# A change to a kernel

A Trainium2 kernel in raw Bass. Each change is traced through the code before it is run; then its result is given, and at the end why.

## The kernel

This version passes the check below. Parts that the changes do not touch are left out, as marked.

~~~python
from contextlib import ExitStack
import concourse.bass as bass
from concourse import mybir
ALU = mybir.AluOpType
ACT = mybir.ActivationFunctionType
AX = mybir.AxisListType
F32 = mybir.dt.float32
BF16 = mybir.dt.bfloat16
I32 = mybir.dt.int32
F16 = mybir.dt.float16
P = 128
BATCH, TOKENS, EMB = 4, 2048, 256
HEADS = 16
HDIM = EMB // HEADS
HIDDEN = 1024
TABLE = 499
EPS = 1e-5
KT = EMB // P
HT = HIDDEN // P
CHUNK = 512
TPC = CHUNK // P
CHUNKS = BATCH * TOKENS // CHUNK
CPB = TOKENS // CHUNK
NHEAD = BATCH * HEADS
# ... lines 25 to 27 left out
SROWS = PAIRS * HDIM
MROWS = SROWS + PARTS
SLOTS = 3
VCOLS = 32
STEPS = QT
HALVES = 2
AHEAD = 4
FIRST_KEY = TOKENS - CHUNK
ORDER = "0m1m2v3"
WWIDE = CHUNK + 3 * P
# ... lines 38 to 47 stand in the diff
ATT_BANK = 3
MAX_BANKS = (4, 6)
FIRST_MAX_BANKS = (4, 2)
EARLY = 7
ALL_CHUNKS = QT * CPB
ALL_UNITS = QT * HALVES
ATT_STEP, PEAK_STEP = 3, STEPS - AHEAD + 2
ATT_AT, PEAK_AT = CPB * (ATT_STEP - 1), CPB * (PEAK_STEP - 1)
def place_of(chunk):
    return chunk + (chunk >= ATT_AT) + (chunk >= PEAK_AT)
ATT_PLACE, PEAK_PLACE, FIRST_PEAK_PLACE = ATT_AT, PEAK_AT + 1, -1 - CPB
CHUNK_AT = {place_of(c): c for c in range(-CPB, ALL_CHUNKS)}
def max_bank(head, half):
    return (FIRST_MAX_BANKS if isinstance(head, int) and head == 0 else MAX_BANKS)[half]
def bank_at(place):
    return TURN_BANKS[place % 3]
def at_least(engine, sem, value):
    if isinstance(value, int) and value <= 0:
        return
    engine.wait_ge(sem, value)
def build(nc, x, wq, bq, wk, bk, wv, bv, wp, bp, table, temperature, w1, b1, w2, b2, out):
    with ExitStack() as ctx:
        def sb(name, shape, dt=F32):
            return ctx.enter_context(nc.sbuf_tensor(name, shape, dt))
        def sem(name):
            return ctx.enter_context(nc.semaphore(name))
        parts_dram = nc.dram_tensor("parts_dram", [2, PARTS, BATCH * EMB, TOKENS], BF16).ap()
        base_dram = nc.dram_tensor("base_dram", [BATCH * TOKENS, EMB], F32).ap()
        delta_dram = nc.dram_tensor("delta_dram", [2, HEADS, DELTA], F32).ap()
        ident = sb("ident", [P, P])
        ident16 = sb("ident16", [P, P], BF16)
# ... lines 79 to 91 stand in the diff
        bq_col = sb("bq_col", [P, KT])
        bk_col = sb("bk_col", [P, KT])
        b1_col = sb("b1_col", [P, HT])
        bv_row = sb("bv_row", [P, EMB])
        b2_row = sb("b2_row", [P, EMB])
        x_in = sb("x_in", [P, X_SLOTS, TPC, EMB])
        stats = sb("stats", [P, TPC, 6])
        wait_here = sb("wait_here", [P, 1])
        moments = sb("moments", [P, TPC, 2])
        std = sb("std", [P, TPC])
        rstd = sb("rstd", [P, TPC])
        eps_col = sb("eps_col", [P, 1])
# ... lines 104 to 120 stand in the diff
        base = sb("base", [P, TPC, EMB])
        stack_room = sb("stack_room", [P, 2, SLOTS, TOKENS], BF16)
        q_stack = stack_room[:, 0]
        k_stack = stack_room[:, 1]
        exps = hid[:].rearrange("p (a b) c -> p a (b c)", a=2)
        v_ones = sb("v_ones", [P, QT, VCOLS])
        bias_max = xn[:].rearrange("p t c -> p (t c)")[:, 0:WWIDE]
        bias_exp = xt[:, 0]
        peaks = sb("peaks", [P, QT, CPB])
# ... lines 130 to 134 left out
        att_t = xt_rest[:, 0]
        rden = sb("rden", [P, TPC, CPB])
        w_raw = (exps[:, 0], vo[:, NHEAD - HT:NHEAD].rearrange("p n t d -> p (n t d)"))
        signs = (k_stack[:, 0], k_stack[:, 1])
        negative = k_stack[:, 2]
        room = q_stack.rearrange("p s t -> p (s t)").bitcast(F32)
        table_in = room[:, 0:4 * HEADS].rearrange("p (t h) -> p t h", t=4)
        bp_row = room[:, EMB:2 * EMB]
        table_t = room[0:HEADS, 2 * EMB:2 * EMB + TABLE]
# ... lines 144 to 149 stand in the diff
        base_in = x_in
        ps = ctx.enter_context(nc.psum_tensor("ps", [P, 8, CHUNK], F32))
        proj_loaded = sem("proj_loaded")
        w1_loaded = sem("w1_loaded")
        w_loaded = sem("w_loaded")
        consts = sem("consts")
# ... lines 156 to 161 stand in the diff
        sign_turned = sem("sign_turned")
        sign_copied = sem("sign_copied")
        table_turned = sem("table_turned")
        table_copied = sem("table_copied")
        alpha2_copied = sem("alpha2_copied")
        delta_ok = sem("delta_ok")
        delta_stored = sem("delta_stored")
        x_loaded = sem("x_loaded")
        ln_step = sem("ln_step")
        var_ok = sem("var_ok")
        std_ok = sem("std_ok")
# ... lines 173 to 181 stand in the diff
        qkv_taken = sem("qkv_taken")
        h_ready = sem("h_ready")
        h_taken = sem("h_taken")
        y_ready = sem("y_ready")
# ... lines 186 to 229 left out
        block = ctx.enter_context(nc.Block())
        @block.sync
        def _(sp):
            def row(v):
                return bass.AP(tensor=v.tensor, offset=v.offset, ap=[[0, P], [1, v.shape[0]]])
# ... lines 235 to 249 stand in the diff
            sp.dma_start(table_in[:, 0:3], table[0:3 * P, :].rearrange("(t p) h -> p t h", p=P)).then_inc(w_loaded, 16)
            sp.dma_start(table_in[0:TABLE - 3 * P, 3], table[3 * P:TABLE, :]).then_inc(w_loaded, 16)
            sp.dma_start(b2_row[:, :], row(b2)).then_inc(w_loaded, 16)
            sp.dma_start(bp_row[:, :], row(bp)).then_inc(w_loaded, 16)
            sp.dma_start(w_raw[1].rearrange("p (t c) -> p t c", t=KT), w2.rearrange("(t p) c -> p t c", p=P)).then_inc(w_loaded, 16)
            sp.dma_start(wproj[:], weight(wp)).then_inc(w_loaded, 16)
            def load_x(c):
                sp.wait_ge(x_loaded, 16 * c)
                sp.dma_start(x_in[:, bass.ds(c % X_SLOTS, 1)], x_rows[:, bass.ds(c, 1)]).then_inc(x_loaded, 16)
            def store_parts(c):
                rows = (c // CPB) * EMB
                cols = (c % CPB) * CHUNK
                for i in range(ITEMS):
                    sp.wait_ge(split_ok, ITEMS * c + i + 1)
                    dst = parts_dram[i // KT, :, bass.ds(rows + (i % KT) * P, P), bass.ds(cols, CHUNK)]
                    sp.dma_start(dst.rearrange("a r c -> r a c"), qk_part[:, i % 2]).then_inc(part_stored[i % 2], 16)
            def store_base(c):
                sp.wait_ge(base_ok, c + 1)
                sp.dma_start(base_rows[:, bass.ds(c, 1)], base[:]).then_inc(base_stored, 16)
            def load_stack(n):
                slot = n % SLOTS
                at_least(sp, stack_loaded, 16 * 12 * n)
                at = 0
                for a in range(PARTS):
                    k = PARTS - a
                    for j in range(k):
                        sp.dma_start(q_stack[at + j * HDIM:at + (j + 1) * HDIM, bass.ds(slot, 1), :],
                                     parts_dram[0, a, bass.ds(n * HDIM, HDIM), :]).then_inc(stack_loaded, 16)
                    for j in range(k):
                        sp.dma_start(k_stack[at + j * HDIM:at + (j + 1) * HDIM, bass.ds(slot, 1), :],
                                     parts_dram[1, j, bass.ds(n * HDIM, HDIM), :]).then_inc(stack_loaded, 16)
                    at += k * HDIM
            def toeplitz(which, n, width):
                r = delta_dram[which, bass.ds(n % HEADS, 1), 0:width]
                return bass.AP(tensor=r.tensor, offset=r.offset, ap=[[1, P], [1, width]])
            def load_bias_max(n):
                if not isinstance(n, int) or n > 0:
# ... lines 287 to 303 left out
            for i in range(2):
                sp.wait_ge(part_stored[i], 16 * 2 * CPB)
# ... lines 306 to 317 left out
            def load_bias_exp(n):
                at_least(sp, scores_biased, 4 * n)
                sp.dma_start(bias_exp[:, :], toeplitz(1, n, CHUNK)).then_inc(bias_exp_loaded, 16)
            def load_peak(n):
                sp.wait_ge(peak_copied, n + 1)
                dst = q_stack[SROWS:MROWS, bass.ds(n % SLOTS, 1), :].rearrange("a s (t p) -> a (s t) p", p=P)
                sp.dma_start(dst, peak_rows[:, :]).then_inc(peak_loaded, 16)
            load_bias_max(1)
            load_peak(0)
            def head_loads(n, stack=True, peaks_too=True):
                if stack:
                    at_least(sp, scores_ready, ALL_CHUNKS * n)
# ... lines 330 to 340 left out
            def load_base(g, j):
                sp.dma_start(base_in[:, j], base_rows[:, bass.ds(g, 1)]).then_inc(base_loaded[j], 16)
            def store_out(g, j):
                sp.wait_ge(out_ok, g + 1)
                sp.dma_start(out_rows[:, bass.ds(g, 1)], base_in[:, j]).then_inc(out_stored[j], 16)
# ... lines 346 to 356 left out
        @block.tensor
        def _(pe):
            def turn_x(c):
                pe.wait_ge(xn_ok, c + 1)
                for k in range(KT):
                    at_least(pe, xt_ok, KT * c - KT + k + 1)
# ... lines 363 to 371 stand in the diff
                        at_least(pe, h_taken, HT * c - 4 + (i + 2) % 4 + 1)
# ... lines 373 to 393 stand in the diff
                        pe.wait_ge(qkv_taken, 6 * c + i - 3)
                    else:
# ... lines 396 to 404 stand in the diff
                for j in range(2):
                    at_least(pe, y_taken[j], c)
                    for t in range(2):
                        tile = 2 * j + t
                        cols = slice(tile * P, (tile + 1) * P)
                        for m in range(HT):
                            if tile == 0:
# ... lines 412 to 418 stand in the diff
                    last.then_inc(y_ready, 1)
                    if between:
                        between((2 * j + 1) * HT // 2 + HT // 2 - 1)
            def turn_signs(which, groups):
                pe.wait_ge(signs_ok, which + 1)
                for g in groups:
                    if g >= 2:
                        pe.wait_ge(sign_copied, SIGN_GROUPS * which + g - 1)
                    for j in range(TPC):
                        if not which:
                            k, t = g % KT, (g // KT) * TPC + j
                            at = (t * KT + k) * P
                        else:
                            k, t = g % KT, (g // KT) * TPC + j
                            at = (k * HT + t) * P
                        last = pe.transpose(ps[:, g % 2, :].bitcast(BF16)[:, j * P:(j + 1) * P],
                                            signs[which][:, at:at + P], ident16[:, :])
                    last.then_inc(sign_turned, 1)
            def with_signs(c, which):
                if c > 0:
                    pe.wait_ge(xt_ok, KT * (c + 1))
                    turn_signs(which, range(2))
                    qkv(c, range(2))
                else:
                    qkv(c, range(2))
                    turn_signs(which, range(2))
                    qkv(c, range(2, 4))
                turn_signs(which, range(2, SIGN_GROUPS))
                qkv(c, range(4 if c == 0 else 2, len(MADE)))
                pe.wait_ge(sign_copied, SIGN_GROUPS * (which + 1))
            first, second = range(HT // 2), range(HT // 2, HT)
            pe.wait_ge(ident_ok, 2)
            turn_x(0)
            pe.wait_ge(proj_loaded, 16 * PROJ_LOADS)
            with_signs(0, 0)
            pe.wait_ge(w_loaded, 16 * LOADS)
            for t in range(4):
                rows = P if t < 3 else TABLE - 3 * P
                last = pe.transpose(ps[0:HEADS, 7, t * P:t * P + rows], table_in[0:rows, t, :], ident[0:rows, 0:rows])
            last.then_inc(table_turned, 1)
            hidden(0, range(AHEAD_OF_TURNS))
            turn_x(1)
            hidden(0, range(AHEAD_OF_TURNS, HT))
            with_signs(1, 1)
            pe.wait_ge(table_copied, 1)
# ... lines 464 to 471 stand in the diff
            hidden(1, second)
            def chunk(c):
                qkv(c)
                ffn_out(c - 1)
# ... lines 476 to 480 left out
            qkv(CHUNKS - 1)
            ffn_out(CHUNKS - 2)
            hidden(CHUNKS - 1, range(HT))
            def unit(n, s, half):
                if s == 0 and half == 0:
                    pe.wait_ge(stack_loaded, 16 * 12 * (n + 1))
                at_least(pe, unit_done, ALL_UNITS * n + HALVES * s + half - 1)
                for j in range(2):
                    at = (2 * half + j) * CHUNK
                    bank = max_bank(n, half) + j
                    last = pe.matmul(ps[:, bank, :],
                                     q_stack[0:SROWS, bass.ds(n % SLOTS, 1), s * P:(s + 1) * P],
                                     k_stack[0:SROWS, bass.ds(n % SLOTS, 1), at:at + CHUNK], start=True, stop=True)
# ... lines 494 to 500 left out
            def bank_free(n, place):
                before = place - 3
                first, final = (isinstance(n, int) and n == k for k in (0, NHEAD - 1))
                if before == ATT_PLACE and not first:
                    pe.wait_ge(att_ok, n)
                elif before == PEAK_PLACE and not final:
                    pe.wait_ge(peak_copied, n + 2)
                elif before == FIRST_PEAK_PLACE and first:
                    pe.wait_ge(peak_copied, 1)
                else:
                    if before in (ATT_PLACE, PEAK_PLACE):
                        before -= 3
                    if before >= -CPB:
                        pe.wait_ge(exp_done, ALL_CHUNKS * n + CPB + CHUNK_AT[before] + 1)
# ... lines 515 to 538 left out
            def times_v(n, kt):
                pe.wait_ge(exp_done, ALL_CHUNKS * n + CPB * (kt + 1))
# ... lines 541 to 589 left out
            def turn_o(g, i):
                pe.wait_ge(o_copied, g + 1)
                for k in range(KT):
                    at_least(pe, ot_ok[k], g - 1)
                    for t in range(TPC):
                        last = pe.transpose(ps[:, 2 * i + k, t * P:(t + 1) * P], o_in[i][:, t, k * P:(k + 1) * P],
                                            ident[:, :])
                    last.then_inc(o_turned, 1)
            def project(g, i):
                for k in range(KT):
                    pe.wait_ge(ot_ok[k], g + 1)
                at_least(pe, out_ok, g - 1)
                for j in range(2):
                    for t in range(2):
                        for k in range(KT):
                            tile = 2 * j + t
                            last = pe.matmul(ps[:, 4 + 2 * i + j, t * EMB:(t + 1) * EMB],
# ... lines 607 to 609 left out
            def pair(r, more=True):
# ... lines 611 to 616 left out
            pair(0)
            with pe.Fori(1, CHUNKS // 2 - 1) as r:
                pair(r)
            pair(CHUNKS // 2 - 1, more=False)
        @block.scalar
        def _(act):
            def turned_signs(which, groups=range(SIGN_GROUPS)):
                for g in groups:
                    act.wait_ge(sign_turned, SIGN_GROUPS * which + g + 1)
                    src = ps[:, g % 2, :].bitcast(BF16)[:, 0:CHUNK]
# ... lines 627 to 644 stand in the diff
                act.activation(std[:, :], moments[:, :, 1], ACT.Sqrt, bias=eps_col[:, 0:1]).then_inc(std_ok, 1)
            def take_xt(c):
                at_least(act, qkv_ready, 6 * c)
                at_least(act, xt_parts_ok, KT * c)
                for k in range(KT):
                    act.wait_ge(xt_turned, KT * c + k + 1)
                    act.activation(xt[:, k, :], ps[:, k, :], ACT.Copy).then_inc(xt_ok, 1)
            def gelus(c, tiles):
                if tiles[0] == 0:
                    at_least(act, hid_parts_ok, HT * c)
                for m in tiles:
                    act.wait_ge(h_ready, HT * c + m + 1)
                    act.activation(hid[:, m, :], ps[:, 2 + (len(MADE) + m) % 4, :], ACT.Gelu,
                                   bias=b1_col[:, m:m + 1], scale=alpha1[:, m:m + 1]).then_inc(h_taken, 1)
            def parts_qk(c, items):
                for i in items:
                    s = i % 2
                    act.wait_ge(qkv_taken, 6 * c + SPLIT[i] + 1)
                    at_least(act, part_stored[s], 16 * (2 * c + i // 2))
                    act.activation(qk_part[:, s, 0, :], qk_val[:, s, :], ACT.Copy).then_inc(part1_ok, 1)
                for i in items:
                    s = i % 2
                    act.wait_ge(rest_ok, ITEMS * c + i + 1)
                    act.activation(qk_part[:, s, 1, :], qk_rest[:, s, :], ACT.Copy).then_inc(part2_ok, 1)
# ... lines 669 to 697 left out
            def exp(n, kt):
                at_least(act, pv_done, QT * n + kt - 1)
                for c in range(CPB):
                    act.wait_ge(scores_ready, ALL_CHUNKS * n + CPB * kt + c + 1)
# ... lines 702 to 706 left out
            def take_att(n):
                act.wait_ge(pv_done, QT * (n + 1))
                act.activation(att_t[:, :], ps[:, ATT_BANK, :], ACT.Copy).then_inc(att_copied, 1)
            def take_peak(n):
# ... lines 711 to 713 left out
                bank = bank_at(FIRST_PEAK_PLACE if early else PEAK_PLACE)
                act.activation(peak_rows[:, :], ps[:, bank, :].bitcast(BF16)[0:PARTS * QT, 0:P],
                               ACT.Copy).then_inc(peak_copied, 1)
# ... lines 717 to 734 left out
            def copy_o(g, i):
                at_least(act, o_turned, KT * (g - 1))
                for t in range(TPC):
                    last = act.activation(o_in[i][:, t, :].rearrange("p (h d) -> p h d", h=HEADS),
                                          vo[:, bass.ds((g // CPB) * HEADS, HEADS),
                                             bass.ds((g % CPB) * TPC + t, 1), :].rearrange("p h o d -> p h (o d)"),
                                          ACT.Copy)
# ... lines 742 to 747 left out
        @block.vector
        def _(dve):
            count = [0]
            def link(ins):
                count[0] += 1
                ins.then_inc(setup_step, 1)
                dve.wait_ge(setup_step, count[0])
            LN_STEPS = TPC + 1
            def moments_of(c):
                steps = LN_STEPS * c
                dve.wait_ge(x_loaded, 16 * (c + 1))
                slot = bass.ds(c % X_SLOTS, 1)
# ... lines 760 to 767 left out
            def layernorm(c):
                steps = LN_STEPS * c
                slot = bass.ds(c % X_SLOTS, 1)
                dve.wait_ge(std_ok, c + 1)
                dve.reciprocal(rstd[:, :], std[:, :]).then_inc(ln_step, 1)
                dve.wait_ge(ln_step, steps + TPC + 1)
                at_least(dve, xt_turned, KT * c)
                for t in range(TPC):
                    last = dve.tensor_scalar(xn[:, t, :], x_in[:, slot, t, :].rearrange("p a c -> p (a c)"),
# ... lines 777 to 792 stand in the diff
                    src = ps[:, 2 + i % 4, :]
                    if what != "v":
# ... lines 795 to 813 stand in the diff
                    pair = (m, m + 1)
                    for k in pair:
                        dve.wait_ge(h_taken, HT * c + k + 1)
                        dve.tensor_scalar(hid_high[:, k, :], hid[:, k, :], hid_inverse[:, k:k + 1], None,
# ... lines 818 to 830 stand in the diff
                    dve.wait_ge(y_ready, 2 * c + j + 1)
                    dve.tensor_tensor(base[:, 2 * j:2 * j + 2, :], ps[:, 6 + j, :].rearrange("p (t c) -> p t c", t=2),
                                      alpha2_row[:, None, :].to_broadcast([P, 2, EMB]), ALU.mult).then_inc(y_taken[j], 1)
            def sign(which):
                raw = w_raw[which]
                link(dve.tensor_scalar(negative, raw, 0.0, None, ALU.is_lt))
                dve.scalar_tensor_tensor(out=signs[which], in0=raw, scalar=0.0, in1=negative,
                                         op0=ALU.is_gt, op1=ALU.subtract).then_inc(signs_ok, 1)
            def mean(which, dst, tiles, length):
                raw = w_raw[which]
                dve.wait_ge(signs_ok, which + 1)
                link(dve.scalar_tensor_tensor(out=raw, in0=raw, scalar=-1.0, in1=raw, op0=ALU.mult, op1=ALU.max))
                link(dve.tensor_reduce(dst, raw.rearrange("p (t c) -> p t c", t=tiles), AX.X, ALU.add))
                return dve.tensor_scalar(dst, dst, 1.0 / length, None, ALU.mult)
            def hidden_scales():
                link(dve.scalar_tensor_tensor(out=hid_bound[:, :], in0=b1_col[:, :], scalar=-1.0, in1=b1_col[:, :],
# ... lines 847 to 862 stand in the diff
            dve.memset(delta_rev[:, :], 0.0)
            link(dve.memset(eps_col[:, :], EPS))
            moments_of(0)
            layernorm(0)
            dve.wait_ge(proj_loaded, 16 * PROJ_LOADS)
# ... lines 868 to 873 stand in the diff
            mean(0, alpha1[:, :], HT, EMB).then_inc(alpha1_ok, 1)
            dve.wait_ge(alpha1_ok, 1)
            hidden_scales()
            take_qkv(0, range(2, 4))
            split_xt(0)
            take_qkv(0, late)
            moments_of(1)
            layernorm(1)
# ... lines 882 to 887 stand in the diff
            dve.tensor_tensor(b2_row[:, :], b2_row[:, :], bp_row[:, :], ALU.add).then_inc(consts, 1)
            split_hid(0, range(HT // 2))
            take_qkv(1, range(2, 4))
            split_hid(0, range(HT // 2, HT))
# ... lines 892 to 898 stand in the diff
            layernorm(2)
            dve.wait_ge(table_copied, 1)
            link(dve.tensor_scalar(delta[:, 0:TABLE], table_t[:, 0:TABLE], table_t[:, TABLE - 1:TABLE],
# ... lines 902 to 923 stand in the diff
            split_hid(CHUNKS - 1)
            def units(n, s):
                if s == 0:
                    at_least(dve, peak_ok, n)
                for half in range(HALVES):
                    dve.wait_ge(unit_ready, ALL_UNITS * n + HALVES * s + half + 1)
                    bank = max_bank(n, half)
                    if s < 4 and half == 1:
                        dve.tensor_reduce(peaks[:, s, 2:3], ps[:, bank, :], AX.X, ALU.max)
# ... lines 933 to 935 left out
                        top = P * s + CHUNK - 1
                        stop = top - CHUNK
                        rev = bias_max[:, top:(stop if stop >= 0 else None):-1]
                        src = ps[:, bank + 1, :]
                        dve.tensor_tensor_reduce(out=src, in0=src, in1=rev, scale=1.0, scalar=-3.0e38,
                                                 op0=ALU.add, op1=ALU.max,
                                                 accum_out=peaks[:, s, 3:4]).then_inc(unit_done, 1)
                    else:
                        dve.tensor_reduce(peaks[:, s, 2 * half:2 * half + 2], ps[:, bank:bank + 2, :],
                                          AX.X, ALU.max).then_inc(unit_done, 1)
            def take_max(n):
                dve.wait_ge(unit_done, ALL_UNITS * (n + 1))
                at_least(dve, peak_split, n)
                dve.tensor_reduce(peak[:, :], peaks[:, :, :], AX.X, ALU.max).then_inc(peak_ok, 1)
            def bias_scores(n, kt):
# ... lines 951 to 953 left out
                dve.wait_ge(scores_ready, ALL_CHUNKS * n + CPB * kt + 1)
                width = P * (t + 1)
                bank = bank_at(place_of(CPB * (kt - 1)))
                dve.tensor_tensor(ps[:, bank, 0:width], ps[:, bank, 0:width], bias_exp[:, width - 1::-1],
                                  ALU.add).then_inc(scores_biased, 1)
            def normalise(n):
                dve.wait_ge(att_turned, n + 1)
                att = ps[:, bank_at(ATT_PLACE), :].rearrange("p (t c d) -> p t c d", t=TPC, c=CPB)
                dve.reciprocal(rden[:, :, :], att[:, :, :, HDIM]).then_inc(rden_ok, 1)
                dve.wait_ge(rden_ok, n + 1)
                dst = vo[:, bass.ds(n, 1), :, :].rearrange("p n (c t) d -> p t (n c) d", t=TPC)
# ... lines 965 to 997 left out
            def take_o(g, i):
                at_least(dve, proj_ready, 2 * (g - 1))
                for k in range(KT):
                    dve.wait_ge(o_turned, KT * g + k + 1)
                    dve.tensor_copy(o_t[i][:, k, :], ps[:, 2 * i + k, :]).then_inc(ot_ok[k], 1)
            def sum_out(g, r, i):
                dve.wait_ge(base_loaded[i], 16 * (r + 1))
                for j in range(2):
                    dve.wait_ge(proj_ready, 2 * g + j + 1)
                    dst = base_in[:, i, 2 * j:2 * j + 2, :].rearrange("p t c -> p (t c)")
                    last = dve.tensor_tensor(dst, ps[:, 4 + 2 * i + j, :], dst, ALU.add)
                last.then_inc(out_ok, 1)
            def pair(r, more=True):
# ... lines 1011 to 1021 left out
        def _(pool):
# ... lines 1023 to 1031 left out
            for m in (ident, ident16):
                pool.affine_select(out=m[:, :], in_=m[:, :], compare_op=ALU.not_equal, fill=1.0, base=0,
                                   pattern=[[-1, P]], channel_multiplier=1).then_inc(ident_ok, 1)
            def add_base(c):
# ... lines 1036 to 1038 left out
                pool.tensor_tensor(base[:], base[:], x_in[:, slot].rearrange("p a t c -> p (a t) c"),
                                   ALU.add).then_inc(base_step, 1)
                pool.wait_ge(base_step, c + 1)
                pool.tensor_tensor(base[:], base[:], b2_row[:, None, :].to_broadcast([P, TPC, EMB]),
                                   ALU.add).then_inc(base_ok, 1)
            def rests_qk(c, items):
                for i in items:
                    s = i % 2
                    pool.wait_ge(part1_ok, ITEMS * c + i + 1)
                    pool.tensor_tensor(qk_rest[:, s, :], qk_val[:, s, :], qk_part[:, s, 0, :],
                                       ALU.subtract).then_inc(rest_ok, 1)
                for i in items:
                    s = i % 2
                    pool.wait_ge(part2_ok, ITEMS * c + i + 1)
                    pool.tensor_tensor(qk_part[:, s, 2, :], qk_rest[:, s, :], qk_part[:, s, 1, :],
                                       ALU.subtract).then_inc(split_ok, 1)
# ... lines 1055 to 1062 left out
            def copy_v(n, part):
                at_least(pool, pv_done, QT * n - (8 if part == 0 else 0))
                rows = slice(8 * part, 8 * part + 8)
                convert(v_ones[:, rows, 0:HDIM],
                                 vo[:, bass.ds(n, 1), rows, :].rearrange("p n t d -> p (n t) d")).then_inc(v_copied, 1)
            def split_peak(n):
# ... lines 1069 to 1071 left out
                pool.tensor_tensor(neg_peak[:, 0, :], zeros[:, :], peak[:, :], ALU.subtract).then_inc(peak_step, 1)
# ... lines 1073 to 1075 left out
                pool.tensor_tensor(neg_peak[:, 1, :], neg_peak[:, 0, :], peak_parts[:, 0, :],
                                   ALU.subtract).then_inc(peak_step, 1)
# ... lines 1078 to 1080 left out
                pool.tensor_tensor(peak_parts[:, 2, :], neg_peak[:, 1, :], peak_parts[:, 1, :],
                                   ALU.subtract).then_inc(peak_split, 1)
# ... lines 1083 to 1086 left out
            pool.wait_ge(qkv_taken, 6 * CHUNKS)
# ... lines 1088 to 1111 left out
~~~

## The check

Each version is built for the chip and then run in the instruction-level simulator with its race detector on. The run must end, and the outputs must be finite and agree with the reference within bounds. A version can fail by a data race, a semaphore race, a deadlock, NaN or inf, wrong values, a read of memory that it has not written, or a refusal by the build. The simulator fills memory that was never written with NaN and refuses most reads of bytes that still belong to an earlier tile. The race detector takes semaphore waits and drains, with what follows from them, as order. Queue order serves between TensorE's matmuls and transposes, except in the row-tile case below; on another engine it does not order a compute instruction's write after an earlier compute instruction's read, whatever the distance. It also counts as data races, when nothing orders them, two engines on one PSUM bank and 32-partition quadrant, reads included; two matmuls from different row tiles of one tiling mode into one bank and quadrant; and two Pool instructions in which different Q7 cores both read or both write the same 16 partitions, the cores being counted from each operand's start partition. A wait on an engine's compute instruction covers its earlier compute instructions. Most reads of SBUF or PSUM bytes last written under another tensor's name are refused, padding included.

## Change 1, to the kernel above

~~~diff
--- before.py
+++ after.py
@@ -38,10 +38,11 @@
 REV = CHUNK + P - 2
 DELTA = 1024
 ITEMS = 2 * KT
-LOW = 2.0 ** 11
+X_SCALE = 2.0 ** 11
 TOP = 2.0 ** 12
 EXPONENT, ONE_TWICE = 0x7F800000, 0x7F000000
 X_SLOTS = 3
+WHOLE = 2
 MADE = [("q", 0), ("q", 1), ("v", 0), ("v", 1), ("k", 0), ("k", 1)]
 SPLIT = [i for i, (what, _) in enumerate(MADE) if what != "v"]
 TURN_BANKS = (0, 1, 2)
@@ -79,13 +80,11 @@
         scale = sb("scale", [P, 1])
         wproj = sb("wproj", [P, KT, EMB])
         vo = sb("vo", [P, NHEAD, QT, HDIM])
-        wq_sb = sb("wq_sb", [P, KT, EMB])
-        wk_sb = sb("wk_sb", [P, KT, EMB])
-        wv_sb = sb("wv_sb", [P, KT, EMB])
-        sign1 = sb("sign1", [P, KT, HIDDEN], F16)
-        sign1_low = sb("sign1_low", [P, KT, HIDDEN], F16)
+        w_qkv = sb("w_qkv", [P, 3, KT, EMB])
+        w_high = sb("w_high", [P, 3, KT, EMB], F16)
+        w_low = sb("w_low", [P, 3, KT, EMB], F16)
+        sign1 = sb("sign1", [P, KT, HIDDEN], BF16)
         sign2 = sb("sign2", [P, HT, EMB], BF16)
-        sign2_low = sb("sign2_low", [P, HT, EMB], BF16)
         alpha1 = sb("alpha1", [P, HT])
         alpha2 = sb("alpha2", [P, KT])
         alpha2_row = sb("alpha2_row", [P, EMB])
@@ -104,17 +103,20 @@
         xn = sb("xn", [P, TPC, EMB])
         xt = sb("xt", [P, KT, CHUNK])
         xt_rest = sb("xt_rest", [P, KT, CHUNK])
-        xt_high = sb("xt_high", [P, KT, CHUNK], F16)
-        xt_low = sb("xt_low", [P, KT, CHUNK], F16)
+        xt_high = sb("xt_high", [P, 2, KT, CHUNK], F16)
+        xt_low = sb("xt_low", [P, 2, KT, CHUNK], F16)
         hid = sb("hid", [P, HT, CHUNK])
         hid_high = sb("hid_high", [P, HT, CHUNK], F16)
         hid_low = sb("hid_low", [P, HT, CHUNK], F16)
         hid_bound = sb("hid_bound", [P, HT])
         hid_scale = sb("hid_scale", [P, HT])
-        hid_scale_neg = sb("hid_scale_neg", [P, HT])
-        hid_scale_low = sb("hid_scale_low", [P, HT])
         hid_inverse = sb("hid_inverse", [P, HT])
-        hid_inverse_low = sb("hid_inverse_low", [P, HT])
+        w_ends = sb("w_ends", [P, 2])
+        w_bound = sb("w_bound", [P, 1])
+        w_scale = sb("w_scale", [P, 1])
+        w_inverse = sb("w_inverse", [P, 1])
+        kv_factor = sb("kv_factor", [P, 1])
+        q_factor = sb("q_factor", [P, 1])
         qk_val = sb("qk_val", [P, 2, CHUNK])
         qk_rest = sb("qk_rest", [P, 2, CHUNK])
         qk_part = sb("qk_part", [P, 2, PARTS, CHUNK], BF16)
@@ -144,6 +146,7 @@
         delta = room[0:HEADS, DELTA:2 * DELTA]
         delta_rev = room[0:HEADS, 2 * DELTA:3 * DELTA]
         diag = base[:, 0:KT, 0:P]
+        w_diag = base[:, KT + 1, 0:P]
         all_ones = base[:, KT, 0:P]
         o_in = (xn, base)
         o_t = (xt, xt_rest)
@@ -156,6 +159,8 @@
         ident_ok = sem("ident_ok")
         setup_step = sem("setup_step")
         signs_ok = sem("signs_ok")
+        w_diag_ok = sem("w_diag_ok")
+        w_parts_ok = sem("w_parts_ok")
         alpha1_ok = sem("alpha1_ok")
         scales_ok = sem("scales_ok")
         alpha2_turned = sem("alpha2_turned")
@@ -173,9 +178,8 @@
         xn_ok = sem("xn_ok")
         xt_turned = sem("xt_turned")
         xt_ok = sem("xt_ok")
-        xt_step = sem("xt_step")
+        xt_high_ok = sem("xt_high_ok")
         xt_parts_ok = sem("xt_parts_ok")
-        hid_step = sem("hid_step")
         hid_high_ok = sem("hid_high_ok")
         hid_parts_ok = sem("hid_parts_ok")
         qkv_ready = sem("qkv_ready")
@@ -235,15 +239,15 @@
             def weight(w):
                 return w.rearrange("(t p) c -> p t c", p=P)
             sp.dma_start(x_in[:, 0], x_rows[:, 0]).then_inc(x_loaded, 16)
-            sp.dma_start(wq_sb[:], weight(wq)).then_inc(proj_loaded, 16)
+            sp.dma_start(w_qkv[:, 0], weight(wq)).then_inc(proj_loaded, 16)
             sp.dma_start(scale[:, :], row(temperature)).then_inc(proj_loaded, 16)
             sp.dma_start(bq_col[:, :], bq.rearrange("(t p) -> p t", p=P),
                          allow_slow_non_contiguous=True).then_inc(proj_loaded, 16)
             sp.dma_start(bk_col[:, :], bk.rearrange("(t p) -> p t", p=P),
                          allow_slow_non_contiguous=True).then_inc(proj_loaded, 16)
             sp.dma_start(bv_row[:, :], row(bv)).then_inc(proj_loaded, 16)
-            sp.dma_start(wv_sb[:], weight(wv)).then_inc(proj_loaded, 16)
-            sp.dma_start(wk_sb[:], weight(wk)).then_inc(proj_loaded, 16)
+            sp.dma_start(w_qkv[:, 2], weight(wv)).then_inc(proj_loaded, 16)
+            sp.dma_start(w_qkv[:, 1], weight(wk)).then_inc(proj_loaded, 16)
             sp.dma_start(b1_col[:, :], b1.rearrange("(t p) -> p t", p=P),
                          allow_slow_non_contiguous=True).then_inc(w1_loaded, 16)
             sp.dma_start(w_raw[0].rearrange("p (t c) -> p t c", t=HT), w1.rearrange("(t p) c -> p t c", p=P)).then_inc(w1_loaded, 16)
@@ -363,9 +367,16 @@
                     for t in range(TPC):
                         last = pe.transpose(ps[:, k, t * P:(t + 1) * P], xn[:, t, k * P:(k + 1) * P], ident[:, :])
                     last.then_inc(xt_turned, 1)
+            def parts_of(c):
+                return (xs[:, bass.ds(c % 2, 1)].rearrange("p a k t -> p (a k) t") for xs in (xt_high, xt_low))
             def qkv(c, items=range(len(MADE))):
-                if items[0] == 0:
+                whole = isinstance(c, int) and c < WHOLE
+                if items[0] == 0 and whole:
                     pe.wait_ge(xt_ok, KT * (c + 1))
+                elif items[0] == 0:
+                    pe.wait_ge(w_parts_ok, 1)
+                    pe.wait_ge(xt_parts_ok, KT * (c + 1))
+                high, low = parts_of(c)
                 for i in items:
                     what, j = MADE[i]
                     if i < 4:
@@ -373,21 +384,28 @@
                     else:
                         pe.wait_ge(qkv_taken, 6 * c + i - 3)
                     bank = 2 + i % 4
-                    if what != "v":
-                        w = wq_sb if what == "q" else wk_sb
-                        for k in range(KT):
-                            last = pe.matmul(ps[:, bank, :], w[:, k, j * P:(j + 1) * P], xt[:, k, :],
-                                             start=(k == 0), stop=(k == KT - 1))
+                    which = "qkv".index(what)
+                    if whole:
+                        terms = ((w_qkv, xt),)
                     else:
-                        for t in range(2):
-                            tile = 2 * j + t
-                            for k in range(KT):
-                                last = pe.matmul(ps[:, bank, t * EMB:(t + 1) * EMB], xt[:, k, tile * P:(tile + 1) * P],
-                                                 wv_sb[:, k, :], start=(k == 0), stop=(k == KT - 1))
+                        terms = ((w_high, high), (w_high, low), (w_low, high))
+                    for t in range(1 if what != "v" else 2):
+                        todo = [(k, w, xs) for k in range(KT) for w, xs in terms]
+                        for at, (k, w, xs) in enumerate(todo):
+                            start, stop = at == 0, at == len(todo) - 1
+                            if what != "v":
+                                last = pe.matmul(ps[:, bank, :], w[:, which, k, j * P:(j + 1) * P], xs[:, k, :],
+                                                 start=start, stop=stop)
+                            else:
+                                tile = 2 * j + t
+                                last = pe.matmul(ps[:, bank, t * EMB:(t + 1) * EMB],
+                                                 xs[:, k, tile * P:(tile + 1) * P], w[:, which, k, :],
+                                                 start=start, stop=stop)
                     last.then_inc(qkv_ready, 1)
             def hidden(c, tiles):
                 if tiles[0] == 0:
                     pe.wait_ge(xt_parts_ok, KT * (c + 1))
+                high, low = parts_of(c)
                 for m in tiles:
                     i = len(MADE) + m
                     if m < 4:
@@ -396,9 +414,9 @@
                         pe.wait_ge(h_taken, HT * c + m - 3)
                     for k in range(KT):
                         cols = slice(m * P, (m + 1) * P)
-                        pe.matmul(ps[:, 2 + i % 4, :], sign1[:, k, cols], xt_high[:, k, :],
+                        pe.matmul(ps[:, 2 + i % 4, :], sign1[:, k, cols], high[:, k, :],
                                   start=(k == 0), stop=False)
-                        last = pe.matmul(ps[:, 2 + i % 4, :], sign1_low[:, k, cols], xt_low[:, k, :],
+                        last = pe.matmul(ps[:, 2 + i % 4, :], sign1[:, k, cols], low[:, k, :],
                                          start=False, stop=(k == KT - 1))
                     last.then_inc(h_ready, 1)
             def ffn_out(c, between=None):
@@ -412,7 +430,7 @@
                                 pe.wait_ge(hid_parts_ok, HT * c + m + 1)
                             dst = ps[:, 6 + j, t * EMB:(t + 1) * EMB]
                             pe.matmul(dst, hid_high[:, m, cols], sign2[:, m, :], start=(m == 0), stop=False)
-                            last = pe.matmul(dst, hid_low[:, m, cols], sign2_low[:, m, :], start=False,
+                            last = pe.matmul(dst, hid_low[:, m, cols], sign2[:, m, :], start=False,
                                              stop=(m == HT - 1))
                             if between and m % 2 and (t, m) != (1, HT - 1):
                                 between(tile * HT // 2 + m // 2)
@@ -464,8 +482,9 @@
             ffn_out(0)
             pe.wait_ge(alpha2_turned, 1)
             for k in range(KT):
-                last = pe.matmul(ps[:, 0, k * P:(k + 1) * P], all_ones, diag[:, k], start=True, stop=True)
-            last.then_inc(alpha2_turned, 1)
+                pe.matmul(ps[:, 0, k * P:(k + 1) * P], all_ones, diag[:, k], start=True, stop=True)
+            pe.wait_ge(w_diag_ok, 1)
+            pe.matmul(ps[:, 0, EMB:EMB + P], all_ones, w_diag, start=True, stop=True).then_inc(alpha2_turned, 1)
             hidden(1, first)
             pe.wait_ge(alpha2_copied, 1)
             turn_x(2)
@@ -627,18 +646,14 @@
                     k, t = g % KT, (g // KT) * TPC
                     if not which:
                         cols = slice(t * P, (t + TPC) * P)
-                        act.activation(sign1_low[:, k, cols], src, ACT.Copy, scale=1.0 / LOW)
-                        dst = sign1[:, k, cols]
-                        act.activation(dst, src, ACT.Copy).then_inc(sign_copied, 1)
+                        act.activation(sign1[:, k, cols], src, ACT.Copy, scale=1.0 / X_SCALE).then_inc(sign_copied, 1)
                     else:
                         if g == 0:
                             act.wait_ge(scales_ok, 1)
                         for j in range(TPC):
                             block, m = src[:, j * P:(j + 1) * P], t + j
-                            act.activation(sign2[:, m, k * P:(k + 1) * P], block, ACT.Copy,
-                                           scale=hid_scale[:, m:m + 1])
-                            last = act.activation(sign2_low[:, m, k * P:(k + 1) * P], block, ACT.Copy,
-                                                  scale=hid_scale_low[:, m:m + 1])
+                            last = act.activation(sign2[:, m, k * P:(k + 1) * P], block, ACT.Copy,
+                                                  scale=hid_scale[:, m:m + 1])
                         last.then_inc(sign_copied, 1)
             def root(c):
                 act.wait_ge(var_ok, c + 1)
@@ -777,16 +792,18 @@
                                              moments[:, t, 0:1], rstd[:, t:t + 1], ALU.subtract, ALU.mult)
                 last.then_inc(xn_ok, 1)
             def split_xt(c):
-                at_least(dve, h_ready, HT * c)
+                at_least(dve, h_ready, HT * (c - 1))
+                high, low = (xs[:, bass.ds(c % 2, 1)].rearrange("p a k t -> p (a k) t") for xs in (xt_high, xt_low))
                 for k in range(KT):
-                    done = 2 * (KT * c + k)
                     dve.wait_ge(xt_ok, KT * c + k + 1)
-                    dve.tensor_copy(xt_high[:, k, :], xt[:, k, :]).then_inc(xt_step, 1)
-                    dve.wait_ge(xt_step, done + 1)
-                    dve.tensor_tensor(xt_rest[:, k, :], xt[:, k, :], xt_high[:, k, :], ALU.subtract).then_inc(xt_step, 1)
-                    dve.wait_ge(xt_step, done + 2)
-                    dve.tensor_scalar(xt_low[:, k, :], xt_rest[:, k, :], LOW, None, ALU.mult).then_inc(xt_parts_ok, 1)
+                    dve.tensor_scalar(high[:, k, :], xt[:, k, :], X_SCALE, None, ALU.mult).then_inc(xt_high_ok, 1)
+                for k in range(KT):
+                    dve.wait_ge(xt_high_ok, KT * c + k + 1)
+                    dve.scalar_tensor_tensor(out=low[:, k, :], in0=xt[:, k, :], scalar=X_SCALE,
+                                             in1=high[:, k, :], op0=ALU.mult,
+                                             op1=ALU.subtract).then_inc(xt_parts_ok, 1)
             def take_qkv(c, items):
+                whole = isinstance(c, int) and c < WHOLE
                 for i in items:
                     what, j = MADE[i]
                     dve.wait_ge(qkv_ready, 6 * c + i + 1)
@@ -795,19 +812,25 @@
                         at = SPLIT.index(i)
                         s = at % 2
                         at_least(dve, split_ok, ITEMS * c + at - 1)
-                        b = (bq_col if what == "q" else bk_col)[:, j:j + 1]
-                        if what == "q":
-                            dve.tensor_scalar(qk_val[:, s, :], src, b, scale[:, 0:1], ALU.add,
-                                              ALU.mult).then_inc(qkv_taken, 1)
+                        bias = (bq_col if what == "q" else bk_col)[:, j:j + 1]
+                        factor = (scale if what == "q" else None) if whole else (q_factor if what == "q" else kv_factor)
+                        if factor is None:
+                            dve.tensor_scalar(qk_val[:, s, :], src, bias, None, ALU.add).then_inc(qkv_taken, 1)
                         else:
-                            dve.tensor_scalar(qk_val[:, s, :], src, b, None, ALU.add).then_inc(qkv_taken, 1)
+                            dve.tensor_scalar(qk_val[:, s, :], src, factor[:, 0:1], bias, ALU.mult,
+                                              ALU.add).then_inc(qkv_taken, 1)
                     else:
                         for t in range(2):
                             kt = (c % CPB) * TPC + 2 * j + t
-                            last = dve.tensor_tensor(
-                                vo[:, bass.ds((c // CPB) * HEADS, HEADS), bass.ds(kt, 1), :].rearrange("p h o d -> p h (o d)"),
-                                src[:, t * EMB:(t + 1) * EMB].rearrange("p (h d) -> p h d", h=HEADS),
-                                bv_row[:, :].rearrange("p (h d) -> p h d", h=HEADS), ALU.add)
+                            dst = vo[:, bass.ds((c // CPB) * HEADS, HEADS), bass.ds(kt, 1), :].rearrange(
+                                "p h o d -> p h (o d)")
+                            made = src[:, t * EMB:(t + 1) * EMB].rearrange("p (h d) -> p h d", h=HEADS)
+                            bias = bv_row[:, :].rearrange("p (h d) -> p h d", h=HEADS)
+                            if whole:
+                                last = dve.tensor_tensor(dst, made, bias, ALU.add)
+                            else:
+                                last = dve.scalar_tensor_tensor(out=dst, in0=made, scalar=kv_factor[:, 0:1], in1=bias,
+                                                                op0=ALU.mult, op1=ALU.add)
                         last.then_inc(qkv_taken, 1)
             def split_hid(c, tiles=range(HT)):
                 for m in tiles[::2]:
@@ -818,13 +841,9 @@
                                           ALU.mult).then_inc(hid_high_ok, 1)
                     for k in pair:
                         dve.wait_ge(hid_high_ok, HT * c + k + 1)
-                        dve.scalar_tensor_tensor(out=hid[:, k, :], in0=hid_high[:, k, :],
-                                                 scalar=hid_scale_neg[:, k:k + 1], in1=hid[:, k, :],
-                                                 op0=ALU.mult, op1=ALU.add).then_inc(hid_step, 1)
-                    for k in pair:
-                        dve.wait_ge(hid_step, HT * c + k + 1)
-                        dve.tensor_scalar(hid_low[:, k, :], hid[:, k, :], hid_inverse_low[:, k:k + 1], None,
-                                          ALU.mult).then_inc(hid_parts_ok, 1)
+                        dve.scalar_tensor_tensor(out=hid_low[:, k, :], in0=hid[:, k, :],
+                                                 scalar=hid_inverse[:, k:k + 1], in1=hid_high[:, k, :],
+                                                 op0=ALU.mult, op1=ALU.subtract).then_inc(hid_parts_ok, 1)
             def take_y(c, which=range(2)):
                 at_least(dve, base_stored, 16 * c)
                 for j in which:
@@ -847,16 +866,30 @@
                                               op0=ALU.mult, op1=ALU.max))
                 link(dve.scalar_tensor_tensor(out=hid_bound[:, :], in0=alpha1[:, :], scalar=float(EMB),
                                               in1=hid_bound[:, :], op0=ALU.mult, op1=ALU.add))
-                link(dve.tensor_scalar(hid_bound[:, :], hid_bound[:, :], 2.0 ** -100, None, ALU.max))
-                link(dve.tensor_scalar(hid_scale[:, :].bitcast(I32), hid_bound[:, :].bitcast(I32), EXPONENT, None,
+                powers(hid_bound, hid_scale, hid_inverse).then_inc(scales_ok, 1)
+            def powers(bound, scale, inverse):
+                link(dve.tensor_scalar(bound[:, :], bound[:, :], 2.0 ** -100, None, ALU.max))
+                link(dve.tensor_scalar(scale[:, :].bitcast(I32), bound[:, :].bitcast(I32), EXPONENT, None,
                                        ALU.bitwise_and))
-                link(dve.tensor_scalar(hid_inverse[:, :].bitcast(I32), hid_scale[:, :].bitcast(I32), -1, ONE_TWICE,
+                link(dve.tensor_scalar(inverse[:, :].bitcast(I32), scale[:, :].bitcast(I32), -1, ONE_TWICE,
                                        ALU.mult, ALU.add))
-                link(dve.tensor_scalar(hid_scale[:, :], hid_scale[:, :], 1.0 / TOP, None, ALU.mult))
-                link(dve.tensor_scalar(hid_inverse[:, :], hid_inverse[:, :], TOP, None, ALU.mult))
-                dve.tensor_scalar(hid_scale_neg[:, :], hid_scale[:, :], -1.0, None, ALU.mult)
-                dve.tensor_scalar(hid_scale_low[:, :], hid_scale[:, :], 1.0 / LOW, None, ALU.mult)
-                dve.tensor_scalar(hid_inverse_low[:, :], hid_inverse[:, :], LOW, None, ALU.mult).then_inc(scales_ok, 1)
+                dve.tensor_scalar(scale[:, :], scale[:, :], 1.0 / TOP, None, ALU.mult)
+                return dve.tensor_scalar(inverse[:, :], inverse[:, :], TOP, None, ALU.mult)
+            def largest_w():
+                flat = w_qkv[:].rearrange("p a t c -> p (a t c)")
+                dve.tensor_reduce(w_ends[:, 0:1], flat, AX.X, ALU.max)
+                link(dve.tensor_reduce(w_ends[:, 1:2], flat, AX.X, ALU.min))
+                link(dve.scalar_tensor_tensor(out=w_bound[:, :], in0=w_ends[:, 1:2], scalar=-1.0, in1=w_ends[:, 0:1],
+                                              op0=ALU.mult, op1=ALU.max))
+                dve.tensor_scalar(w_diag, ident[:, :], w_bound[:, 0:1], None, ALU.mult).then_inc(w_diag_ok, 1)
+            def split_w():
+                link(powers(w_bound, w_scale, w_inverse))
+                link(dve.tensor_scalar(kv_factor[:, :], w_scale[:, :], 1.0 / X_SCALE, None, ALU.mult))
+                dve.tensor_tensor(q_factor[:, :], kv_factor[:, :], scale[:, :], ALU.mult)
+                whole, high, low = (w[:].rearrange("p a t c -> p (a t c)") for w in (w_qkv, w_high, w_low))
+                link(dve.tensor_scalar(high, whole, w_inverse[:, 0:1], None, ALU.mult))
+                dve.scalar_tensor_tensor(out=low, in0=whole, scalar=w_inverse[:, 0:1], in1=high,
+                                         op0=ALU.mult, op1=ALU.subtract).then_inc(w_parts_ok, 1)
             early, late = range(4), range(4, len(MADE))
             dve.memset(all_ones, 1.0)
             dve.memset(delta[:, :], 0.0)
@@ -868,6 +901,7 @@
             link(dve.tensor_scalar(scale[:, :], scale[:, :], 0.1, 10.0, ALU.max, ALU.min))
             link(dve.tensor_scalar(scale[:, :], scale[:, :], float(EMB) ** 0.5, None, ALU.mult))
             link(dve.reciprocal(scale[:, :], scale[:, :]))
+            link(dve.tensor_scalar(bq_col[:, :], bq_col[:, :], scale[:, 0:1], None, ALU.mult))
             dve.wait_ge(w1_loaded, 16 * W1_LOADS)
             sign(0)
             take_qkv(0, range(2))
@@ -882,6 +916,8 @@
             dve.wait_ge(w_loaded, 16 * LOADS)
             sign(1)
             moments_of(2)
+            dve.wait_ge(ident_ok, 2)
+            largest_w()
             take_qkv(1, range(2))
             dve.wait_ge(table_turned, 1)
             dve.tensor_copy(table_t[:, 0:TABLE], ps[0:HEADS, 7, 0:TABLE]).then_inc(table_copied, 1)
@@ -892,7 +928,6 @@
             take_qkv(1, late)
             split_xt(1)
             link(mean(1, alpha2[:, :], KT, HIDDEN))
-            dve.wait_ge(ident_ok, 2)
             for k in range(KT):
                 last = dve.tensor_scalar(diag[:, k], ident[:, :], alpha2[:, k:k + 1], None, ALU.mult)
             last.then_inc(alpha2_turned, 1)
@@ -902,22 +937,26 @@
                                    scale[0:HEADS, 0:1], ALU.subtract, ALU.mult))
             dve.tensor_copy(delta_rev[:, 0:REV + 1], delta[:, REV::-1]).then_inc(delta_ok, 1)
             dve.wait_ge(alpha2_turned, 2)
-            dve.tensor_copy(alpha2_row[:, :], ps[:, 0, 0:EMB]).then_inc(alpha2_copied, 1)
+            dve.tensor_copy(alpha2_row[:, :], ps[:, 0, 0:EMB])
+            dve.tensor_reduce(w_bound[:, :], ps[:, 0, EMB:EMB + P], AX.X, ALU.max).then_inc(alpha2_copied, 1)
             dve.wait_ge(alpha2_copied, 1)
+            split_w()
             take_y(0)
-            split_hid(1)
+            split_hid(1, range(HT // 2))
+            split_xt(2)
+            split_hid(1, range(HT // 2, HT))
             def chunk(c):
                 take_qkv(c, range(2))
                 moments_of(c + 1)
                 take_qkv(c, range(2, len(MADE)))
                 layernorm(c + 1)
-                split_xt(c)
                 take_y(c - 1)
-                split_hid(c)
+                split_hid(c, range(HT // 2))
+                split_xt(c + 1)
+                split_hid(c, range(HT // 2, HT))
             with dve.Fori(2, CHUNKS - 1) as c:
                 chunk(c)
             take_qkv(CHUNKS - 1, early)
-            split_xt(CHUNKS - 1)
             take_qkv(CHUNKS - 1, late)
             take_y(CHUNKS - 2)
             dve.memset(v_ones[:, :, HDIM:VCOLS], 1.0).then_inc(ones_ok, 1)
~~~

### Trace

1. Hunks in order.
 - Constants: `LOW` becomes `X_SCALE` (2^11); `WHOLE = 2` is new.
 - Buffers: three weights merge into `w_qkv`; `w_high`, `w_low` are new; `sign1` becomes BF16; `sign1_low` and `sign2_low` go; `xt_high`/`xt_low` get two slots; `w_*` and factor columns arrive; `w_diag` is a view of `base[:, 3]`.
 - Semaphores: `w_diag_ok`, `w_parts_ok`, `xt_high_ok` in; `xt_step`, `hid_step` out.
 - sync: weight DMA destinations.
 - PE: `qkv` uses three fp16 terms from chunk 2; `hidden`, `ffn_out` each use one sign tensor for high and low; an extra matmul goes into bank 0.
 - ACT: sign copies.
 - DVE: `split_xt`, `take_qkv`, `split_hid`, `powers`, `largest_w`, `split_w`, `bq_col` scaling, new order of splits.

2. Space. Removed: 4096 + 4096 B of low signs and 96 B of columns. Added: 2·3072 B for the weight halves, 4096 B for second slots, 28 B of columns. Net about +2 KiB. The printed large tensors (vo 65536, stack_room 24576, hid 16384, hid parts 16384, x_in 12288 and the rest) come to about 202,500 B; the unprinted ones around the peaks look small. Against about 212,992 usable bytes there is room, with the left-out lines unsummed.

3. Is `split_xt` safe on its two slots? Chunk c writes slot c%2, last read by `qkv(c-2)` and `hidden(c-2)`. `at_least(dve, h_ready, HT * (c - 1))` is reached when `hidden(c-2)` has ended. c=2 needs 8, which is hidden(0); c=15 needs 112, which is hidden(13). PE matmuls complete in order, so the earlier qkv reads are covered. DVE's own old read of `high` reached PE through `xt_parts_ok` and came back through `h_ready`. Inside a chunk, `xt_high_ok` KT*c+k+1 orders each read of `high`: chunk 2 waits for 5 and 6. The low half closes on that wait.

4. Is `xt` overwritten early? `take_xt(c)` waits `qkv_ready` 6c and `xt_parts_ok` KT*c. Both readers for chunks 0 and 1 (PE and DVE) are covered; later only DVE reads, and `xt_parts_ok` sits on its last read. Closed.

5. Could moving `split_xt` deadlock? Before the loop DVE runs split_hid(1, 0..3), split_xt(2), split_hid(1, 4..7). split_xt(2) needs xt_ok 5 and 6, hence `turn_x(2)`, which follows `alpha2_copied`, already posted, and xn_ok 3 from layernorm(2), issued earlier. ACT's take_xt(2) needs qkv_ready 12 and xt_parts_ok 4, both earlier. In chunk c, split_xt(c+1) needs layernorm(c+1), ahead of it in the same body, and hidden(c-1). The second half of split_hid(c) is needed by ffn_out(c), which PE issues after `qkv(c+1)`. PE lines 476–480 and ACT's loop are left out, but a turn for c+1 must lie in PE's loop, since nothing after it turns chunk 15. `Fori(2, CHUNKS - 1)` ends with c=14, so split_xt(15) runs there and the removed call after the loop is matched. No cycle appears in printed lines.

6. Does PE see the new operands? From c=2, qkv waits `w_parts_ok` 1 and `xt_parts_ok` KT*(c+1). `split_w()` precedes the loop, so both are met. Chunks 0 and 1 are Python ints and keep fp32; `take_qkv` tests the same condition, so factors and matmuls agree. A loop register is not an int on either side.

7. `largest_w`: `w_qkv` is whole after `proj_loaded`, and its seven load lines keep their count. Two reductions then a link; the wait on the second covers the first. w_bound is linked before `w_diag`. `ident_ok` 2 has moved up with its reader. `w_diag` occupies base[:,3,0:128]; diag uses rows 0–1 and all_ones row 2, with no overlap. PE waits `w_diag_ok`, multiplies into bank 0 columns 256–383, and `alpha2_turned` reaches 2. Does `start=True` there hurt the earlier columns? The Trainium skill's PSUM page says only bits are cleared, not data, and those groups are finished. DVE reads bank 0 after 2; PE reuses it only after `alpha2_copied`.

8. Is rewriting `w_bound` a write after an unordered read? Its reader is the w_diag op, which raised `w_diag_ok`; PE waited on it and then raised `alpha2_turned`; DVE waited for 2. The chain orders it. take_y(0) overwrites base after the same chain.

9. `powers`: the last two ops carry no inner link. In `split_w` the return is linked and covers both. In `hidden_scales` only `scales_ok` is raised, and DVE itself reads `hid_inverse` in split_hid(0). What stands between? sign(1) contains a `link`, a wait on a later DVE instruction, which covers the earlier write. ACT waits `scales_ok` before reading `hid_scale`. q_factor is followed by a link too; kv_factor has its own.

10. Removed `hid_step`: hid is no longer updated in place. The low op reads hid and `hid_high` after `hid_high_ok` HT*c+k+1 and raises `hid_parts_ok`, for which gelus waits before rewriting. Rewriting hid parts follows take_y(c-1), whose y_ready comes after PE's reads.

11. Values. |xn| is at most about 16, so times 2048 gives 32,768, below fp16's limit. Weights scale under 2·4096. high·high + high·low + low·high leaves an error near 2^-22. `kv_factor` = 2^e/4096/2048 undoes both scales. For q: src·scale·kv + bq·scale, with `bq_col` scaled once and linked. In hidden, ±1/2048 is exact in bf16 and applies to high + low, giving x. In ffn, hid·inverse is split and `sign2` carries hid_scale, an exact power of two. The cross sum over partitions gives w_bound[j] in every row, and its max is the global bound.

12. Legality. scalar_tensor_tensor for v has one PSUM input and an SBUF bias. The bf16 stationary with fp16 moving mixes two 2-byte types, and the ffn pair mixed them already in the other direction; no fp32 operand joins it. The slot views merge a size-1 dim. All operands start at partition 0.

13. Weighing: no fault found. The riskiest new access is the DVE write of `high` two chunks later, closed by `at_least(dve, h_ready, HT * (c - 1))`. The remaining doubt lies in ACT's unprinted order and in left-out lines. The forecast is that the check will pass.

Verdict before the run: it passes the check (chance of passing: 86 in 100).

### Result

The version passed the check.

## Why change 1 passed

A near version deadlocked:

~~~text
DeadlockException: Deadlock detected!
simulate(): machine quiescent with 6 timeline(s) still parked — deadlock:
  Core 0: PE waits for DVE, DVE waits for PE.
  The program has branches, so an instruction said to be still to come may never run.
  Core 0: PE is stuck at I-5550 (FusedRegOps, just before kernel.py:394): xt_parts_ok (Sem127) is 4 and must be >= 6. DVE I-4640 (TensorScalarPtr, kernel.py:797) would add 1, but comes 49 instructions after I-5623, where DVE is stuck; 3 more instructions would add to it.
[cut]
~~~

From that version to this one (the hunks that bear on the fault; 5 others are left out):

~~~diff
--- before.py
+++ after.py
@@ -104,6 +104,6 @@
         xt = sb("xt", [P, KT, CHUNK])
         xt_rest = sb("xt_rest", [P, KT, CHUNK])
-        xt_high = sb("xt_high", [P, KT, CHUNK], F16)
-        xt_low = sb("xt_low", [P, KT, CHUNK], F16)
+        xt_high = sb("xt_high", [P, 2, KT, CHUNK], F16)
+        xt_low = sb("xt_low", [P, 2, KT, CHUNK], F16)
         hid = sb("hid", [P, HT, CHUNK])
         hid_high = sb("hid_high", [P, HT, CHUNK], F16)
@@ -789,12 +793,13 @@
                 last.then_inc(xn_ok, 1)
             def split_xt(c):
-                at_least(dve, h_ready, HT * c)
+                at_least(dve, h_ready, HT * (c - 1))
+                high, low = (xs[:, bass.ds(c % 2, 1)].rearrange("p a k t -> p (a k) t") for xs in (xt_high, xt_low))
                 for k in range(KT):
                     dve.wait_ge(xt_ok, KT * c + k + 1)
-                    dve.tensor_scalar(xt_high[:, k, :], xt[:, k, :], X_SCALE, None, ALU.mult).then_inc(xt_high_ok, 1)
+                    dve.tensor_scalar(high[:, k, :], xt[:, k, :], X_SCALE, None, ALU.mult).then_inc(xt_high_ok, 1)
                 for k in range(KT):
                     dve.wait_ge(xt_high_ok, KT * c + k + 1)
-                    dve.scalar_tensor_tensor(out=xt_low[:, k, :], in0=xt[:, k, :], scalar=X_SCALE,
-                                             in1=xt_high[:, k, :], op0=ALU.mult,
+                    dve.scalar_tensor_tensor(out=low[:, k, :], in0=xt[:, k, :], scalar=X_SCALE,
+                                             in1=high[:, k, :], op0=ALU.mult,
                                              op1=ALU.subtract).then_inc(xt_parts_ok, 1)
             def take_qkv(c, items):
@@ -938,5 +943,7 @@
             split_w()
             take_y(0)
-            split_hid(1)
+            split_hid(1, range(HT // 2))
+            split_xt(2)
+            split_hid(1, range(HT // 2, HT))
             def chunk(c):
                 take_qkv(c, range(2))
@@ -944,11 +951,11 @@
                 take_qkv(c, range(2, len(MADE)))
                 layernorm(c + 1)
-                split_xt(c)
                 take_y(c - 1)
-                split_hid(c)
+                split_hid(c, range(HT // 2))
+                split_xt(c + 1)
+                split_hid(c, range(HT // 2, HT))
             with dve.Fori(2, CHUNKS - 1) as c:
                 chunk(c)
             take_qkv(CHUNKS - 1, early)
-            split_xt(CHUNKS - 1)
             take_qkv(CHUNKS - 1, late)
             take_y(CHUNKS - 2)
~~~

From chunk 2 on, PE's `qkv` waits `pe.wait_ge(xt_parts_ok, KT * (c + 1))` before it makes anything. DVE must therefore split chunk c before it waits for that chunk's products. `split_xt(2)`, placed before `def chunk`, and `split_xt(c + 1)`, placed in the body of chunk c, keep that order. `split_xt(15)` runs on the trip c=14.

The near version had `split_xt(c)` behind `take_qkv(c, range(2))`. PE stood at `xt_parts_ok` 4, needing 6: chunks 0 and 1 give 2·2 = 4, and chunk 2 needs 2·3. The message says DVE waits for PE, with the missing increment 49 instructions past its stuck point. DVE is likely at the `qkv_ready` wait of `take_qkv(2, range(2))`, for 6·2+0+1 = 13. That wait is not in the printed part of the message.

With a single slot, the early split of chunk c+1 would go into halves that `hidden(c)` may still read, so it would have to wait for `hidden(c)`, as the near version's `at_least(dve, h_ready, HT * c)` would make it do. The second slot, `c % 2`, lets DVE write beside them, and `at_least(dve, h_ready, HT * (c - 1))` holds the write until the slot's previous user, chunk c-2, is done: 8 for c=2, 112 for c=15. PE matmuls complete in program order by the Trainium skill's TensorE page, so this covers qkv's reads too. The new order with a single slot was not run.

On a chip. No chip run of this version is shown, and a pass in the simulator leaves that open.

The trace in hindsight. The forecast was right. Step 5 decided it: it placed split_xt(2) before the loop and split_xt(15) in the trip c=14, and found no cycle. Step 3 closed the slot reuse, and its 8 and 112 recount correctly. Step 5 rested partly on left-out PE and ACT loop lines, and step 2 on unprinted sizes; its net growth recounts to 1980 B. The pass settles both doubts for the simulator and build. Step 6 took the `xt_parts_ok` wait as met by citing where `split_w()` stands, and left the split's own place to step 5; that wait is where the near version stopped.

To carry over. When a consumer is switched to a derived copy of its input, check that the engine making the copy issues it before that same engine waits for the consumer's result, in the first trip as well as the loop; if the copy moves earlier, recheck the buffer's last reader.
